# A change to a kernel

A Trainium2 kernel in raw Bass. Each change is traced through the code before it is run; then its result is given, and at the end why.

## The inputs

From the reference program:

~~~python
kernel_name = 'mk_adj_preln_d4_adj_r2_7ad782'
~~~

The reference program's inputs, by name, type and shape:

~~~text
x: float32 [3327, 256]
adj: float32 [3327, 3327]
L0_gnn_W: float32 [256, 256]
L0_gnn_b: float32 [256]
L1_gnn_weight: float32 [256, 256]
L2_gnn_W1: float32 [256, 64]
L2_gnn_W2: float32 [64, 64]
L2_gnn_W3: float32 [256, 64]
L2_gnn_U1: float32 [2, 256, 256]
L2_gnn_U2: float32 [2, 256, 256]
L2_gnn_U3: float32 [2, 256, 256]
L2_gnn_gamma: float32 [256]
L2_gnn_beta: float32 [256]
L3_gnn_t: float32 [1]
L3_gnn_weight: float32 [256, 256]
~~~

## The kernel

This version passes the check below. Parts that the changes do not touch are left out, as marked.

~~~python
from contextlib import ExitStack, contextmanager
import numpy as np
import concourse.bass as bass
from concourse import mybir
F32 = mybir.dt.float32
I32 = mybir.dt.int32
ALU = mybir.AluOpType
ACT = mybir.ActivationFunctionType
AX_X = mybir.AxisListType.X
P = 128
LN_EPS = 1e-5
CLIP = 1e-12
# ... lines 13 to 21 left out
SLOTS = 4
# ... lines 23 to 25 left out
AGG = (0, 7, 14, 20, 26)
# ... lines 27 to 30 left out
def phase_semaphores(nc, prefix=""):
    mine = []
    def new(name):
        mine.append(nc.alloc_semaphore(prefix + name))
        return mine[-1]
    yield new
    nc.clear_and_free_semaphores(mine)
    nc.all_engine_barrier()
def pipeline(eng, tiles, body, depth=2, lead=4):
    def static(u):
        body(u, u % 2, [0 <= u - k < tiles for k in range(depth + 1)])
    for u in range(lead):
        static(u)
    if tiles > lead:
        with eng.Fori(lead, tiles - 1, 2) as u:
            body(u, 0, [True] * (depth + 1))
            body(u + 1, 1, [True] * (depth + 1))
    for u in range(tiles, tiles + depth):
        static(u)
def between_floats(value):
    t = np.float32(3 * value)
    while True:
        t = np.nextafter(t, np.float32(np.inf))
        near = [np.float32(t / np.float32(3))]
        for _ in range(2):
# ... lines 56 to 62 stand in the diff
    D = xin.shape[1]
    DC = D // P
    A = A2.shape[0]
    CW = 512
    CHUNKS = [(c, min(CW, NP - c)) for c in range(0, NP, CW)]
    KC = len(CHUNKS)
    assert NT % 2 == 0 and DC == 2
    NPAD = N + 9
    ctx = ExitStack()
    with ctx:
        def sb(name, shape, dt=F32):
            return ctx.enter_context(nc.sbuf_tensor(name, shape, dt))
        x1_d = nc.dram_tensor("x1_d", [NP, D], F32).ap()
        x2_d = nc.dram_tensor("x2_d", [NP, D], F32).ap()
        x3_d = nc.dram_tensor("x3_d", [NP, D], F32).ap()
# ... lines 78 to 80 left out
        q0_d = nc.dram_tensor("q0_d", [NT, P, P], F32).ap()
        kq_d = nc.dram_tensor("kq_d", [NT, P, 2 * P], F32).ap()
        h3_d = nc.dram_tensor("h3_d", [NT, P, D], F32).ap()
        tiled = lambda d: d.rearrange("(t p) c -> t p c", p=P)
        xin_t, x1_t, x2_t, x3_t = (tiled(d) for d in (xin, x1_d, x2_d, x3_d))
        ident = sb("ident", [P, P])
        ones = sb("ones", [P, 2])
        wd = sb("wd", [P, DC, D])
        wkk = sb("wkk", [P, DC, P])
        wqq = sb("wqq", [P, DC, P])
        ua = sb("ua", [P, DC, 2 * D])
        ub = sb("ub", [P, DC, 2 * D])
        uc = sb("uc", [P, DC, 2 * D])
        bias0 = sb("bias0", [P, D])
# ... lines 95 to 98 left out
        expo = sb("expo", [P, NT])
        ln_const = sb("ln_const", [P, 3])
        rs = sb("rs", [P, NT])
        cs = sb("cs", [P, NT])
        cpart = sb("cpart", [P, 2, NT])
        d0 = sb("d0", [P, NT])
        d1 = sb("d1", [P, NT])
        dinf = sb("dinf", [P, NT], I32)
        zero = sb("zero", [P, NT])
        ir = sb("ir", [P, NT])
# ... lines 109 to 115 stand in the diff
        Hb = big[:, :, D:2 * D]
        Hc = sb("Hc", [P, NT, D])
        K2 = sb("K2", [P, NP])
        stat = sb("stat", [P, 2, 8])
        xt = sb("xt", [P, 2, D])
        xn = sb("xn", [P, 2, D])
        t0 = sb("t0", [P, 2, D])
        xo = sb("xo", [P, 2, 2 * D])
        t1 = xo[:, :, 0:D]
        cc = sb("cc", [P, 2, D])
        junk = sb("junk", [P, NP], mybir.dt.uint8)
        kq = sb("kq", [P, 2, 2 * P])
        hT = kq[:, 0].rearrange("p (c i) -> p c i", c=DC)
        qt = sb("qt", [P, 2, P])
        lg = ctx.enter_context(nc.psum_tensor("lg", [P, 2, 512], F32))
        tr = ctx.enter_context(nc.psum_tensor("tr", [P, 2, 512], F32))
        banks = [ctx.enter_context(nc.psum_tensor(f"bank{i}", [P, 512], F32)) for i in range(4)]
        agg, axp, misc, dense = banks
        def ln_act(act, sems, idx, par, src, dst, func):
            ln_a, ln_p = sems
            nc.scalar.activation(junk[:, 0:D], src, ACT.Copy, accum_out=stat[:, par, 0:1]).then_inc(ln_a, 1)
            act.wait_ge(ln_p, 5 * idx + 1)
            act.wait_ge(ln_a, 2 * idx + 1)
            nc.scalar.activation(junk[:, 0:D], src, ACT.Square, bias=stat[:, par, 1:2],
                                 accum_out=stat[:, par, 2:3]).then_inc(ln_a, 1)
            act.wait_ge(ln_p, 5 * idx + 5)
            act.wait_ge(ln_a, 2 * idx + 2)
            return nc.scalar.activation(dst, src, func, bias=stat[:, par, 5:6], scale=stat[:, par, 4:5])
# ... lines 144 to 156 left out
        with phase_semaphores(nc) as s:
            loaded, idz, made, w12, cdone = (s(n) for n in (
                "c_loaded", "c_ident_zero", "c_made", "c_w12", "c_copied"))
            with nc.Block() as block:
                @block.sync
                def _(sp):
                    chunked = lambda w: w.rearrange("(c p) f -> p c f", p=P)
                    loads = [(wkk[:, :, 0:A], chunked(A3)), (wkk[:, :, A:2 * A], chunked(A3)), (a1t, A1T.rearrange("a (c p) -> a c p", p=P)),
                             (a2, A2), (ua[:], chunked(UA)), (ub[:], chunked(UB)), (uc[:], chunked(UC)),
                             (bias0[:], b0.partition_broadcast(P)), (gam[:], gamma.partition_broadcast(P)),
                             (bet[:], beta.partition_broadcast(P)), (tb[:], tin.partition_broadcast(P))]
                    for dst, src in loads:
                        sp.dma_start(dst, src).then_inc(loaded, 16)
                    sp.wait_ge(loaded, 16 * len(loads))
                @block.gpsimd
                def _(pool):
                    nc.gpsimd.memset(ident[:], 0.0).then_inc(idz, 1)
                    nc.gpsimd.memset(ones[:], 1.0)
                    nc.gpsimd.memset(expo[:], -0.5)
                    for i, value in enumerate((-1.0 / D, 1.0 / D, LN_EPS)):
                        nc.gpsimd.memset(ln_const[:, i:i + 1], value)
                    nc.gpsimd.memset(zero[:], 0.0)
                    pool.wait_ge(idz, 1)
                    nc.gpsimd.affine_select(out=ident[:], in_=ident[:], compare_op=ALU.not_equal, fill=1.0, base=0,
                                            pattern=[[-1, P]], channel_multiplier=1).then_inc(made, 1)
                @block.tensor
                def _(pe):
                    pe.wait_ge(loaded, 16 * 11)
                    for c in range(DC):
                        last = nc.tensor.matmul(misc[:, c * A:(c + 1) * A], a1t[:, c, :], a2, start=True, stop=True)
                    last.then_inc(w12, 1)
                @block.vector
                def _(dve):
                    dve.wait_ge(w12, 1)
                    for half in range(2):
                        nc.vector.tensor_copy(wqq[:, :, half * A:(half + 1) * A],
                                              misc[:, 0:DC * A].rearrange("p (c a) -> p c a", c=DC)).then_inc(cdone, 1)
                    dve.wait_ge(loaded, 16 * 11)
                    nc.vector.tensor_scalar(omt[:], tb[:], -1.0, 1.0, ALU.mult, ALU.add).then_inc(cdone, 1)
# ... lines 196 to 418 stand in the diff
            PT = [ab(f"PT{k}", [P, 2, max(WIDE[k::2]) * P]) for k in range(2)]
            junk_y = ab("junk_y", [P, D], mybir.dt.uint8)
            junk_x = ab("junk_x", [P, D], mybir.dt.uint8)
            stat3 = ab("stat3", [P, 2, 8])
# ... lines 423 to 481 left out
            with phase_semaphores(nc, "att_") as s:
                adj_in = [s(f"adj_in{k}") for k in range(SLOTS)]
# ... lines 484 to 493 left out
                tr_done, pt_copied = s("tr_done"), s("pt_copied")
                agg_part, agg_copied = s("agg_part"), s("agg_copied")
                ax_part, ax_copied = s("ax_part"), s("ax_copied")
                tp_done, tp_copied = s("tp_done"), s("tp_copied")
                ua_done, ub_done, uc_done, qk_done = s("ua_done"), s("ub_done"), s("uc_done"), s("qk_done")
                zt_copied, v_copied, xo_copied, kq_copied = s("zt_copied"), s("v_copied"), s("xo_copied"), s("kq_copied")
                t_ready, z_step, zg_done, y1_done = s("t_ready"), s("z_step"), s("zg_done"), s("y1_done")
                y_ready, c_ready, x_step, x3_done = s("y_ready"), s("c_ready"), s("x_step"), s("x3_done")
# ... lines 502 to 508 stand in the diff
                init, bracketed = s("bracket_step"), s("bracketed")
                with nc.Block() as block:
                    @block.sync
                    def _(sp):
                        def load_chunk(n, k):
                            j0, j1 = AGG[k], AGG[k + 1]
                            sp.dma_start(adj[:, j0:j1], adjT[n % NT, :, j0:j1]).then_inc(adj_in[k], 16)
                        def load_q(t):
                            src = q0_d[t] if t < NT else kq_d[t - NT, :, P:2 * P]
                            sp.dma_start(qt[:, t % 2], src).then_inc(q_in[t % 2], 16)
                        for k in range(SLOTS):
# ... lines 520 to 522 left out
                        for i in range(rounds):
# ... lines 524 to 526 left out
                            if ahead is not None and ahead >= 2 and ahead != NT and ahead != NT + 1:
                                sp.wait_ge(lg_done, SLOTS * (ahead - 1))
# ... lines 529 to 560 left out
                            if i == NT:
                                for q in range(2):
                                    sp.wait_ge(kq_out[q], 16 * (early // 2))
                                sp.wait_ge(lg_done, SLOTS * NT)
                                sp.dma_start(K2[:, 0:early * P].rearrange("p (t i) -> p t i", i=P),
# ... lines 566 to 568 left out
                            if X == NT - 1:
                                for q in range(2):
                                    sp.wait_ge(xo_out[q], 16 * (NT // 2))
                                sp.dma_start(Hc[:], xo_d[:, :, D:2 * D].rearrange("t p c -> p t c")).then_inc(hc_in, 16)
                            if i == NT + LAG:
                                sp.wait_ge(uc_done, NT)
                                sp.wait_ge(ub_done, NT)
                                sp.dma_start(w3, Wg3.rearrange("(c p) f -> p c f", p=P)).then_inc(w3_in, 16)
                            if second(X):
                                sp.wait_ge(x3_done, X - NT + 1)
                                sp.dma_start(x3_t[X - NT], x3b[:, X % 2]).then_inc(x3_out[X % 2], 16)
                            W = last_at(i)
                            if W is not None and W < kept:
# ... lines 582 to 592 stand in the diff
                    def _(pe):
                        mm = nc.tensor.matmul
                        def values(t, k):
                            pe.wait_ge(pt_copied, SLOTS * t + k + 1)
# ... lines 597 to 601 left out
                            for h in range(2):
                                for i in range(WIDE[k]):
                                    j = h * HALF + BLK[k] + i
                                    last = mm(axp[:, 0:D], PT[k % 2][:, h, i * P:(i + 1) * P], Hc[:, j],
                                              start=(k == 0 and h == 0 and i == 0),
                                              stop=(k == SLOTS - 1 and h == 1 and i == WIDE[k] - 1))
                            last.then_inc(ax_part, 1)
                        def turn(t, k):
                            if k == 0:
                                pe.wait_ge(probs_ready, t + 1)
                            if SLOTS * t + k >= 1:
                                pe.wait_ge(pt_copied, SLOTS * t + k)
                            for h in range(2):
                                for i in range(WIDE[k]):
                                    c0 = (h * HALF + BLK[k] + i) * P
                                    last = nc.tensor.transpose(tr[:, h, i * P:(i + 1) * P], E[:, t % 3, c0:c0 + P], ident[:])
                            last.then_inc(tr_done, 1)
# ... lines 619 to 649 left out
                        for i in range(rounds):
                            L, T, X = score_at(i), turn_at(i), post_at(i)
# ... lines 652 to 975 left out
                    def _(dve):
# ... lines 977 to 993 left out
                        def find(t, ahead):
# ... lines 995 to 1035 left out
                            with dve.Fori(0, more):
# ... lines 1037 to 1052 left out
                                V_.match_replace(U[:], mark[:], U[:], MARKED).then_inc(rnd, 1)
# ... lines 1054 to 1060 left out
                                dve.reg_alu(open_rows[0], open_rows[0], NP, ALU.mult)
# ... lines 1062 to 1066 left out
                            V_.reciprocal(rz[:, t % 4:t % 4 + 1], mass[:, 0:1]).then_inc(search, 1)
                            V_.scalar_tensor_tensor(out=e, in0=U[:, 0:N], scalar=0.0, in1=e,
                                                    op0=ALU.is_le, op1=ALU.mult).then_inc(probs_ready, 1)
                            dve.wait_ge(search, count[0] + 1)
                        for i in range(rounds):
                            F, S = exp_at(i), search_at(i)
                            if F is not None:
# ... lines 1074 to 1081 stand in the diff
    x = np.asarray(inputs["x"])
    adj = np.asarray(inputs["adj"])
    n, d = x.shape
    nt = -(-n // P)
    nt += nt % 2
    n_pad = nt * P
    xp = np.zeros((n_pad, d), np.float32)
    xp[:n] = x
    ap = np.zeros((n_pad, n_pad), np.float32)
    ap[:n, :n] = adj
    adjT = np.ascontiguousarray(ap.reshape(nt, P, nt, P).transpose(0, 3, 2, 1))
    w = {k: np.asarray(v) for k, v in inputs.items()}
# ... lines 1094 to 1100 stand in the diff
    }
    nc = bacc.Bacc("TRN2", target_bir_lowering=False, num_devices=1)
    args = {k: nc.dram_tensor(k, a.shape, mybir.dt.from_np(a.dtype), kind="ExternalInput").ap()
            for k, a in arrays.items()}
    out = nc.dram_tensor("out", (n_pad, d), F32, kind="ExternalOutput").ap()
    build(nc, n, out=out, **args)
    r = run_bass_kernel_spmd(nc, [arrays], core_ids=[0])
    return r.results[0]["out"][:n]
~~~

## The check

Each version is built for the chip and then run in the instruction-level simulator with its race detector on. The run must end, and the outputs must be finite and agree with the reference within bounds. A version can fail by a data race, a semaphore race, a deadlock, NaN or inf, wrong values, a read of memory that it has not written, or a refusal by the build. The simulator fills memory that was never written with NaN and refuses most reads of bytes that still belong to an earlier tile. The race detector takes semaphore waits and drains, with what follows from them, as order. Queue order serves between TensorE's matmuls and transposes, except in the row-tile case below; on another engine it does not order a compute instruction's write after an earlier compute instruction's read, whatever the distance. It also counts as data races, when nothing orders them, two engines on one PSUM bank and 32-partition quadrant, reads included; two matmuls from different row tiles of one tiling mode into one bank and quadrant; and two Pool instructions in which different Q7 cores both read or both write the same 16 partitions, the cores being counted from each operand's start partition. A wait on an engine's compute instruction covers its earlier compute instructions. Most reads of SBUF or PSUM bytes last written under another tensor's name are refused, padding included.

## Change 1, to the kernel above

~~~diff
--- before.py
+++ after.py
@@ -56,7 +56,7 @@
             near = [np.nextafter(near[0], np.float32(0))] + near + [np.nextafter(near[-1], np.float32(np.inf))]
         if all(np.float32(3) * e != t and 3 * float(e) != float(t) for e in near):
             return float(min(e for e in near if 3 * float(e) > float(t))), float(t)
-def build(nc, n_nodes, xin, adjR, adjT, W0T, b0, W1g, A1T, A2, A3, UA, UB, UC, gamma, beta, tin, Wg3, out):
+def build(nc, n_nodes, xin, adjT, W0T, b0, W1g, A1T, A2, A3, UA, UB, UC, gamma, beta, tin, Wg3, out):
     N = n_nodes
     NT = xin.shape[0] // P
     NP = NT * P
@@ -109,7 +109,7 @@
         ic = sb("ic", [P, NT])
         adj = sb("adj", [P, NT, P])
         E = sb("E", [P, 3, NP])
-        adj2 = [adj[:], E[:, 0].rearrange("p (j q) -> p j q", q=P)]
+        square = lambda ap: ap if len(ap.shape) == 3 else ap.rearrange("p (j q) -> p j q", q=P)
         a1t, a2 = adj[0:A, 0:DC, :], adj[0:A, DC, 0:A]
         big = sb("big", [P, NT, 2 * D])
         Ha = big[:, :, 0:D]
@@ -196,223 +196,360 @@
                 @block.scalar
                 def _(act):
                     act.wait_ge(cdone, 3)
-        def layer(name, src_t, rowsum=False, rhs=None, plus_self=True, evac=None, dst_t=None,
-                  nxt=None, weight=None, hnext=None, colsum=False):
-            two_stage = nxt is not None
-            use_adj = rowsum or rhs is not None
+        def layer(name, src_t, rhs, evac, dst_t, bufs):
+            attention = evac == "layer1"
+            later = lambda u, k: not isinstance(u, int) or u >= k
             with phase_semaphores(nc, name + "_") as s:
-                weight_in = s("weight_in")
                 adj_in = [s("adj_in0"), s("adj_in1")]
                 x_in = [s("x_in0"), s("x_in1")]
                 x_out = [s("x_out0"), s("x_out1")]
-                agg_done, agg_copied, summed = s("agg_done"), s("agg_copied"), s("col_summed")
+                q_out = [s("q_out0"), s("q_out1")]
+                agg_done, agg_copied = s("agg_done"), s("agg_copied")
                 pre, xnew = s("pre_added"), s("x_new")
-                normed, transposed, hT_ready, dense_done, dense_copied = (
-                    s("normed"), s("transposed"), s("hT_ready"), s("dense_done"), s("dense_copied"))
-                h_kept, rs_ready = s("h_kept"), s("rs_ready")
-                q_out = [s("q_out0"), s("q_out1")]
+                normed, transposed, hT_ready, dense_done, dense_copied, h_kept = (
+                    s("normed"), s("transposed"), s("hT_ready"), s("dense_done"), s("dense_copied"), s("h_kept"))
                 ln = (s("ln_act"), s("ln_pool"))
                 acc = banks[0:2]
-                xsrc = xt if evac is None else xn
                 with nc.Block() as block:
                     @block.sync
                     def _(sp):
                         def body(u, par, live):
-                            if live[0] and use_adj:
-                                if not isinstance(u, int) or u >= 2:
-                                    sp.wait_ge(agg_done, u - 1)
-                                    if colsum:
-                                        sp.wait_ge(summed, u - 1)
-                                src = adjR[u].rearrange("i (j q) -> i j q", q=P) if rowsum else adjT[u]
-                                sp.dma_start(adj2[par], src).then_inc(adj_in[par], 16)
+                            if live[0] and later(u, 2):
+                                sp.wait_ge(agg_done, u - 1)
+                                sp.dma_start(bufs[par], adjT[u]).then_inc(adj_in[par], 16)
                             if live[0]:
-                                if not isinstance(u, int) or u >= 2:
-                                    if evac is None:
-                                        sp.wait_ge(normed, u - 1)
-                                    else:
-                                        sp.wait_ge(xnew, u - 1)
+                                if later(u, 2):
+                                    sp.wait_ge(xnew, u - 1)
                                 sp.dma_start(xt[:, par], src_t[u]).then_inc(x_in[par], 16)
-                            if live[1] and evac is not None:
+                            if live[1]:
                                 sp.wait_ge(xnew, u)
                                 sp.dma_start(dst_t[u - 1], xn[:, 1 - par]).then_inc(x_out[1 - par], 16)
-                            if nxt == "attention" and live[3]:
+                            if attention and live[3]:
                                 sp.wait_ge(dense_copied, u - 2)
                                 sp.dma_start(q0_d[u - 3], qt[:, 1 - par]).then_inc(q_out[1 - par], 16)
-                        if weight is not None:
-                            sp.dma_start(wd[:], weight.rearrange("(c p) f -> p c f", p=P)).then_inc(weight_in, 16)
-                        pipeline(sp, NT, body, depth=3 if nxt == "attention" else 2)
-                        if evac is not None:
-                            for par in range(2):
-                                sp.wait_ge(x_out[par], 16 * (NT // 2))
-                        if nxt == "attention":
-                            for par in range(2):
+                        pipeline(sp, NT, body, depth=3)
+                        for par in range(2):
+                            sp.wait_ge(x_out[par], 16 * (NT // 2))
+                            if attention:
                                 sp.wait_ge(q_out[par], 16 * (NT // 2))
                     @block.tensor
                     def _(pe):
                         def body(u, par, live):
-                            if live[2] and two_stage:
+                            if live[2] and attention:
                                 pe.wait_ge(normed, u - 1)
-                                if not isinstance(u, int) or u >= 3:
+                                if later(u, 3):
                                     pe.wait_ge(hT_ready, u - 2)
                                 for c in range(DC):
                                     last = nc.tensor.transpose(misc[:, c * P:(c + 1) * P], cc[:, par, c * P:(c + 1) * P],
                                                                ident[:])
                                 last.then_inc(transposed, 1)
-                            if live[0] and rhs is not None:
-                                pe.wait_ge(adj_in[par], 8 * u + (16 if par == 0 else 8))
-                                if not isinstance(u, int) or u >= 2:
+                            if live[0]:
+                                if later(u, 2):
+                                    pe.wait_ge(adj_in[par], 8 * u + (0 if par == 0 else -8))
                                     pe.wait_ge(agg_copied, u - 1)
                                 for j in range(NT):
-                                    last = nc.tensor.matmul(acc[par][:, 0:D], adj2[par][:, j], rhs[:, j],
-                                                            start=(j == 0), stop=(j == NT - 1 and not plus_self))
-                                if plus_self:
+                                    last = nc.tensor.matmul(acc[par][:, 0:D], bufs[par][:, j], rhs[:, j],
+                                                            start=(j == 0), stop=(j == NT - 1 and not attention))
+                                if attention:
                                     last = nc.tensor.matmul(acc[par][:, 0:D], ident[:], rhs[:, u],
                                                             start=False, stop=True)
                                 last.then_inc(agg_done, 1)
-                            if live[2] and two_stage:
+                            if live[2] and attention:
                                 pe.wait_ge(hT_ready, u - 1)
-                                if not isinstance(u, int) or u >= 3:
+                                if later(u, 3):
                                     pe.wait_ge(dense_copied, u - 2)
                                 for c in range(DC):
-                                    if nxt == "dense":
-                                        last = nc.tensor.matmul(dense[:, 0:D], hT[:, c], wd[:, c],
-                                                                start=(c == 0), stop=(c == DC - 1))
-                                    else:
-                                        nc.tensor.matmul(dense[:, 0:P], wkk[:, c], hT[:, c],
-                                                         start=(c == 0), stop=(c == DC - 1))
-                                if nxt == "attention":
-                                    for c in range(DC):
-                                        last = nc.tensor.matmul(dense[:, P:2 * P], wqq[:, c], hT[:, c],
-                                                                start=(c == 0), stop=(c == DC - 1))
+                                    nc.tensor.matmul(dense[:, 0:P], wkk[:, c], hT[:, c],
+                                                     start=(c == 0), stop=(c == DC - 1))
+                                for c in range(DC):
+                                    last = nc.tensor.matmul(dense[:, P:2 * P], wqq[:, c], hT[:, c],
+                                                            start=(c == 0), stop=(c == DC - 1))
                                 last.then_inc(dense_done, 1)
-                        if weight is not None:
-                            pe.wait_ge(weight_in, 16)
                         pipeline(pe, NT, body)
                     @block.scalar
                     def _(act):
                         def body(u, par, live):
-                            if live[2] and two_stage:
+                            if live[2] and attention:
                                 act.wait_ge(transposed, u - 1)
-                                if not isinstance(u, int) or u >= 3:
+                                if later(u, 3):
                                     act.wait_ge(dense_done, u - 2)
                                 nc.scalar.activation(hT[:].rearrange("p c i -> p (c i)"), misc[:, 0:D],
                                                      ACT.Copy).then_inc(hT_ready, 1)
-                            if live[0] and evac is not None:
+                            if live[0]:
                                 act.wait_ge(agg_done, u + 1)
-                                if not isinstance(u, int) or u >= 2:
+                                if later(u, 2):
                                     act.wait_ge(xnew, u - 1)
-                                if evac == "layer0":
-                                    nc.scalar.activation(t0[:, par], acc[par][:, 0:D], ACT.Copy,
-                                                         scale=d0[:, bass.ds(u, 1)]).then_inc(agg_copied, 1)
-                                elif evac == "layer1":
+                                if attention:
                                     nc.scalar.activation(t0[:, par], acc[par][:, 0:D], ACT.Relu,
                                                          scale=d1[:, bass.ds(u, 1)]).then_inc(agg_copied, 1)
                                 else:
                                     nc.scalar.activation(t1[:, par], rhs[:, u], ACT.Copy, scale=omt[:])
                                     nc.scalar.activation(t0[:, par], acc[par][:, 0:D], ACT.Copy,
                                                          scale=tb[:]).then_inc(agg_copied, 1)
-                            if live[0] and two_stage:
-                                if evac is None:
-                                    act.wait_ge(x_in[par], 8 * u + (16 if par == 0 else 8))
-                                else:
-                                    act.wait_ge(xnew, u + 1)
-                                if not isinstance(u, int) or u >= 2:
+                            if live[0] and attention:
+                                act.wait_ge(xnew, u + 1)
+                                if later(u, 2):
                                     act.wait_ge(transposed, u - 1)
-                                    if nxt == "attention":
-                                        act.wait_ge(h_kept, u - 1)
-                                ln_act(act, ln, u, par, xsrc[:, par], cc[:, par], ACT.Relu).then_inc(normed, 1)
+                                    act.wait_ge(h_kept, u - 1)
+                                ln_act(act, ln, u, par, xn[:, par], cc[:, par], ACT.Relu).then_inc(normed, 1)
                         pipeline(act, NT, body)
                     @block.gpsimd
                     def _(pool):
                         def body(u, par, live):
-                            if live[0] and evac is not None:
+                            if live[0]:
                                 pool.wait_ge(x_in[par], 8 * u + (16 if par == 0 else 8))
-                                if not isinstance(u, int) or u >= 2:
+                                if later(u, 2):
                                     pool.wait_ge(x_out[par], 8 * u + (0 if par == 0 else -8))
-                                    if two_stage:
+                                    if attention:
                                         pool.wait_ge(normed, u - 1)
-                                if evac == "layer0":
-                                    nc.gpsimd.tensor_tensor(xt[:, par], xt[:, par], bias0[:], ALU.add).then_inc(pre, 1)
-                                    pool.wait_ge(pre, u + 1)
-                                    pool.wait_ge(agg_copied, u + 1)
-                                elif evac == "layer1":
-                                    pool.wait_ge(agg_copied, u + 1)
-                                else:
-                                    pool.wait_ge(agg_copied, u + 1)
+                                pool.wait_ge(agg_copied, u + 1)
+                                if not attention:
                                     nc.gpsimd.tensor_tensor(xt[:, par], xt[:, par], t1[:, par], ALU.add).then_inc(pre, 1)
                                     pool.wait_ge(pre, u + 1)
                                 nc.gpsimd.tensor_tensor(xn[:, par], xt[:, par], t0[:, par], ALU.add).then_inc(xnew, 1)
-                            if live[0] and two_stage:
+                            if live[0] and attention:
                                 ln_pool(pool, ln, u, par)
-                            if live[0] and nxt == "attention":
                                 pool.wait_ge(normed, u + 1)
                                 nc.gpsimd.tensor_copy(Hc[:, u], cc[:, par]).then_inc(h_kept, 1)
                         pipeline(pool, NT, body)
                     @block.vector
                     def _(dve):
                         def body(u, par, live):
-                            if live[0] and rowsum:
-                                dve.wait_ge(adj_in[par], 8 * u + (16 if par == 0 else 8))
-                                nc.vector.reduce_sum(rs[:, bass.ds(u, 1)], adj2[par].rearrange("i j q -> i (j q)"),
-                                                     axis=AX_X).then_inc(agg_done, 1)
-                            if live[0] and colsum:
-                                dve.wait_ge(adj_in[par], 8 * u + (16 if par == 0 else 8))
-                                if not isinstance(u, int) or u >= 2:
-                                    dve.wait_ge(csadd, u - 1)
-                                nc.vector.reduce_sum(cpart[:, par], adj2[par], axis=AX_X).then_inc(summed, 1)
-                                dve.wait_ge(summed, u + 1)
-                                if not isinstance(u, int) or u >= 1:
-                                    dve.wait_ge(csadd, u)
-                                if isinstance(u, int) and u == 0:
-                                    nc.vector.tensor_scalar(cs[:], cpart[:, par], 1.0, None, ALU.add).then_inc(csadd, 1)
-                                else:
-                                    nc.vector.tensor_tensor(cs[:], cs[:], cpart[:, par], ALU.add).then_inc(csadd, 1)
-                            if live[2] and two_stage:
+                            if live[2] and attention:
                                 dve.wait_ge(dense_done, u - 1)
-                                if nxt == "attention":
-                                    if not isinstance(u, int) or u >= 4:
-                                        dve.wait_ge(q_out[par], 8 * (u - 2) + (0 if par == 0 else -8))
-                                    nc.vector.tensor_copy(K2[:, bass.ds((u - 2) * P, P)], dense[:, 0:P])
-                                    nc.vector.tensor_copy(qt[:, par], dense[:, P:2 * P]).then_inc(dense_copied, 1)
-                                elif evac is None:
-                                    nc.vector.tensor_copy(hnext[:, u - 2], dense[:, 0:D]).then_inc(dense_copied, 1)
-                                else:
-                                    nc.vector.tensor_scalar(hnext[:, u - 2], dense[:, 0:D], d1[:, bass.ds(u - 2, 1)], None,
-                                                            ALU.mult).then_inc(dense_copied, 1)
-                        csadd = s("cs_added")
+                                if later(u, 4):
+                                    dve.wait_ge(q_out[par], 8 * (u - 2) + (0 if par == 0 else -8))
+                                nc.vector.tensor_copy(K2[:, bass.ds((u - 2) * P, P)], dense[:, 0:P])
+                                nc.vector.tensor_copy(qt[:, par], dense[:, P:2 * P]).then_inc(dense_copied, 1)
                         pipeline(dve, NT, body)
-                        if rowsum:
-                            dve.wait_ge(agg_done, NT)
-                            nc.vector.tensor_scalar(rs[:], rs[:], 1.0, None, ALU.add).then_inc(agg_copied, 1)
-                            dve.wait_ge(agg_copied, 1)
-                        if colsum:
-                            dve.wait_ge(csadd, NT)
-                            nc.vector.tensor_scalar(cs[:], cs[:], CLIP, None, ALU.max).then_inc(csadd, 1)
-                            dve.wait_ge(csadd, NT + 1)
-                            nc.vector.reciprocal(ic[:], cs[:]).then_inc(csadd, 1)
-                            dve.wait_ge(csadd, NT + 2)
         xz = sb("xz", [P, 2, D])
-        layer("rowsum", xin_t, rowsum=True, nxt="dense", weight=W0T, hnext=Ha)
-        with phase_semaphores(nc) as s:
-            powd, fin = s("n_pow"), s("n_fin")
+        with phase_semaphores(nc, "front_") as s:
+            RING = 4
+            ring = [square(adj[:])] + [square(E[:, k]) for k in range(RING - 1)]
+            w1 = K2[:, 0:DC * D].rearrange("p (c f) -> p c f", c=DC)
+            part = xn[:, :, 0:P]
+            acc = banks[0:2]
+            rsum = tr[:, 0]
+            w_in, first_in = s("w_in"), s("first_in")
+            adj_in = [s(f"adj_in{k}") for k in range(RING)]
+            x_in, x_out = [s("x_in0"), s("x_in1")], [s("x_out0"), s("x_out1")]
+            ln = (s("ln_act"), s("ln_pool"))
+            normed, transposed, hT_ready = s("normed"), s("transposed"), s("hT_ready")
+            dense_done, dense_copied = s("dense_done"), s("dense_copied")
+            reduced, rs_done, rs_copied, powd = s("reduced"), s("rs_done"), s("rs_copied"), s("powd")
+            agg_done, agg_copied = s("agg_done"), s("agg_copied")
+            col_part, col_done, fin = s("col_part"), s("col_done"), s("fin")
+            pre, xnew = s("pre_added"), s("x_new")
+            sweeps = NT + NT - 1
+            hTf = kq[:, 0]
+            def blocks(n):
+                return (0, NT) if n < NT else (n - NT + 1, NT)
             with nc.Block() as block:
+                @block.sync
+                def _(sp):
+                    def load_adj(n):
+                        j0, j1 = blocks(n)
+                        sp.dma_start(ring[n % RING][:, j0:j1], adjT[n % NT, :, j0:j1]).then_inc(adj_in[n % RING], 16)
+                    def load_x(m):
+                        sp.dma_start(xt[:, m % 2], xin_t[m % NT]).then_inc(x_in[m % 2], 16)
+                    load_x(0)
+                    load_adj(0)
+                    load_x(1)
+                    sp.dma_start(wd[:], W0T.rearrange("(c p) f -> p c f", p=P)).then_inc(w_in, 16)
+                    load_adj(1)
+                    load_adj(2)
+                    sp.dma_start(w1, W1g.rearrange("(c p) f -> p c f", p=P)).then_inc(w_in, 16)
+                    for t in range(NT):
+                        sp.wait_ge(normed, t + 1)
+                        load_x(t + 2)
+                        if t >= 1:
+                            sp.wait_ge(agg_done, t)
+                            sp.wait_ge(col_done, t)
+                        load_adj(t + 3)
+                    for u in range(NT):
+                        n = NT + u + 3
+                        if n < sweeps:
+                            sp.wait_ge(agg_done, NT + u)
+                            sp.wait_ge(col_done, NT + u)
+                            load_adj(n)
+                        if u >= 1:
+                            sp.wait_ge(xnew, u)
+                            sp.dma_start(x1_t[u - 1], xn[:, (u - 1) % 2]).then_inc(x_out[(u - 1) % 2], 16)
+                            if u + 1 < NT:
+                                load_x(NT + u + 1)
+                    for k in range(2):
+                        sp.wait_ge(agg_done, sweeps)
+                        sp.wait_ge(col_done, sweeps)
+                        sp.dma_start(ring[k], adjT[k]).then_inc(first_in, 16)
+                    sp.wait_ge(xnew, NT)
+                    sp.dma_start(x1_t[NT - 1], xn[:, (NT - 1) % 2]).then_inc(x_out[(NT - 1) % 2], 16)
+                    for q in range(2):
+                        sp.wait_ge(x_out[q], 16 * (NT // 2))
+                    sp.wait_ge(first_in, 32)
+                @block.tensor
+                def _(pe):
+                    mm = nc.tensor.matmul
+                    def turn(m):
+                        pe.wait_ge(normed, m + 1)
+                        if m >= 1:
+                            pe.wait_ge(hT_ready, m)
+                        for c in range(DC):
+                            last = nc.tensor.transpose(misc[:, c * P:(c + 1) * P], cc[:, m % 2, c * P:(c + 1) * P], ident[:])
+                        last.then_inc(transposed, 1)
+                    def project(m, weight):
+                        pe.wait_ge(hT_ready, m + 1)
+                        if m >= 1:
+                            pe.wait_ge(dense_copied, m)
+                        for c in range(DC):
+                            last = mm(dense[:, 0:D], hTf[:, c * P:(c + 1) * P], weight[:, c], start=(c == 0), stop=(c == DC - 1))
+                        last.then_inc(dense_done, 1)
+                    pe.wait_ge(w_in, 32)
+                    for t in range(NT + 1):
+                        u, v = t, t - 1
+                        if u < NT:
+                            turn(u)
+                            pe.wait_ge(reduced, u + 1)
+                            if u >= 1:
+                                pe.wait_ge(rs_copied, u)
+                            mm(rsum[:, 0:2], part[:, u % 2], ones[:], start=True, stop=True).then_inc(rs_done, 1)
+                        if v >= 0:
+                            pe.wait_ge(adj_in[v % RING], 16 * (v // RING + 1))
+                            if v >= 2:
+                                pe.wait_ge(agg_copied, v - 1)
+                            for j in range(v + 1):
+                                if j == v:
+                                    pe.wait_ge(dense_copied, v + 1)
+                                mm(acc[v % 2][:, 0:D], ring[v % RING][:, j], Ha[:, j], start=(j == 0), stop=False)
+                            mm(acc[v % 2][:, 0:D], ident[:], Ha[:, v], start=False, stop=True).then_inc(agg_done, 1)
+                        if u < NT:
+                            project(u, wd)
+                    for r in range(NT + 2):
+                        u, w = r, r - 2
+                        if w >= 0:
+                            turn(NT + w)
+                        if u < NT - 1:
+                            n = NT + u
+                            pe.wait_ge(adj_in[n % RING], 16 * (n // RING + 1))
+                            pe.wait_ge(agg_copied, n - 1)
+                            for j in range(u + 1, NT):
+                                last = mm(acc[u % 2][:, 0:D], ring[n % RING][:, j], Ha[:, j], start=(j == u + 1), stop=(j == NT - 1))
+                            last.then_inc(agg_done, 1)
+                        if w >= 0:
+                            project(NT + w, w1)
+                @block.scalar
+                def _(act):
+                    go = nc.scalar.activation
+                    def lift(m):
+                        act.wait_ge(transposed, m + 1)
+                        if m >= 1:
+                            act.wait_ge(dense_done, m)
+                        go(hTf, misc[:, 0:D], ACT.Copy).then_inc(hT_ready, 1)
+                    def normalise(m):
+                        if m < NT:
+                            act.wait_ge(x_in[m % 2], 16 * (m // 2 + 1))
+                        else:
+                            act.wait_ge(xnew, m - NT + 1)
+                        if m >= 2:
+                            act.wait_ge(transposed, m - 1)
+                        ln_act(act, ln, m, m % 2, (xt if m < NT else xn)[:, m % 2], cc[:, m % 2], ACT.Relu).then_inc(normed, 1)
+                    normalise(0)
+                    for t in range(NT + 1):
+                        u, v = t, t - 1
+                        if u < NT:
+                            lift(u)
+                        if u + 1 < NT:
+                            normalise(u + 1)
+                        if v >= 0:
+                            act.wait_ge(powd, v + 1)
+                            act.wait_ge(agg_done, v + 1)
+                            go(Hc[:, v], acc[v % 2][:, 0:D], ACT.Copy, scale=d0[:, v:v + 1]).then_inc(agg_copied, 1)
+                    for r in range(NT + 2):
+                        if r >= 2:
+                            lift(NT + r - 2)
+                        if r < NT:
+                            normalise(NT + r)
                 @block.gpsimd
                 def _(pool):
-                    nc.gpsimd.tensor_tensor(d0[:], rs[:], expo[:], ALU.pow).then_inc(powd, 1)
+                    tt = nc.gpsimd.tensor_tensor
+                    ln_pool(pool, ln, 0, 0)
+                    for u in range(NT):
+                        pool.wait_ge(rs_copied, u + 1)
+                        tt(d0[:, u:u + 1], rs[:, u:u + 1], expo[:, 0:1], ALU.pow).then_inc(powd, 1)
+                        if u + 1 < NT:
+                            ln_pool(pool, ln, u + 1, (u + 1) % 2)
+                    for u in range(NT):
+                        q = u % 2
+                        pool.wait_ge(x_in[q], 16 * ((NT + u) // 2 + 1))
+                        tt(xt[:, q], xt[:, q], bias0[:], ALU.add).then_inc(pre, 1)
+                        pool.wait_ge(pre, u + 1)
+                        pool.wait_ge(agg_copied, NT + u + 1)
+                        if u >= 2:
+                            pool.wait_ge(x_out[q], 16 * (u // 2))
+                            pool.wait_ge(normed, NT + u - 1)
+                        else:
+                            pool.wait_ge(rs_done, NT)
+                        tt(xn[:, q], xt[:, q], t0[:, q], ALU.add).then_inc(xnew, 1)
+                        ln_pool(pool, ln, NT + u, q)
                 @block.vector
                 def _(dve):
-                    nc.vector.tensor_scalar(dinf[:], rs[:], 0.0, None, ALU.is_equal).then_inc(fin, 1)
-                    nc.vector.tensor_scalar(ir[:], rs[:], CLIP, None, ALU.max).then_inc(fin, 1)
-                    dve.wait_ge(powd, 1)
-                    nc.vector.tensor_copy(d1[:], d0[:]).then_inc(fin, 1)
-                    dve.wait_ge(fin, 3)
-                    nc.vector.copy_predicated(d1[:], dinf[:], zero[:]).then_inc(fin, 1)
-                    nc.vector.reciprocal(ir[:], ir[:]).then_inc(fin, 1)
-                    for j in range(NT):
-                        nc.vector.tensor_scalar(Ha[:, j], Ha[:, j], d0[:, j:j + 1], None, ALU.mult).then_inc(fin, 1)
-                    dve.wait_ge(fin, 5 + NT)
-        layer("layer0", xin_t, rhs=Ha, evac="layer0", dst_t=x1_t, nxt="dense", weight=W1g, hnext=Hb, colsum=True)
-        layer("layer1", x1_t, rhs=Hb, evac="layer1", dst_t=x2_t, nxt="attention")
+                    V_ = nc.vector
+                    def reduce_rows(u):
+                        dve.wait_ge(adj_in[u % RING], 16 * (u // RING + 1))
+                        if u >= 2:
+                            dve.wait_ge(rs_done, u - 1)
+                        V_.reduce_sum(part[:, u % 2], ring[u % RING].rearrange("p j q -> p q j"), axis=AX_X).then_inc(reduced, 1)
+                    def columns(n):
+                        j0, j1 = (0, n + 1) if n < NT else blocks(n)
+                        dve.wait_ge(adj_in[n % RING], 16 * (n // RING + 1))
+                        V_.reduce_sum(cpart[:, n % 2, j0:j1], ring[n % RING][:, j0:j1], axis=AX_X).then_inc(col_part, 1)
+                        dve.wait_ge(col_part, n + 1)
+                        dve.wait_ge(col_done, n)
+                        V_.tensor_tensor(cs[:, j0:j1], cs[:, j0:j1], cpart[:, n % 2, j0:j1], ALU.add).then_inc(col_done, 1)
+                    V_.memset(cs[:], 1.0).then_inc(fin, 1)
+                    dve.wait_ge(fin, 1)
+                    reduce_rows(0)
+                    for t in range(NT + 1):
+                        if t >= 1:
+                            dve.wait_ge(powd, t)
+                            dve.wait_ge(dense_done, t)
+                            V_.tensor_scalar(Ha[:, t - 1], dense[:, 0:D], d0[:, t - 1:t], None, ALU.mult).then_inc(dense_copied, 1)
+                        if t < NT:
+                            dve.wait_ge(rs_done, t + 1)
+                            V_.tensor_scalar(rs[:, t:t + 1], rsum[:, 0:1], 1.0, None, ALU.add).then_inc(rs_copied, 1)
+                            if t + 1 < NT:
+                                reduce_rows(t + 1)
+                            columns(t)
+                    dve.wait_ge(rs_copied, NT)
+                    V_.tensor_scalar(dinf[:], rs[:], 0.0, None, ALU.is_equal).then_inc(fin, 1)
+                    V_.tensor_scalar(ir[:], rs[:], CLIP, None, ALU.max).then_inc(fin, 1)
+                    V_.tensor_copy(d1[:], d0[:]).then_inc(fin, 1)
+                    dve.wait_ge(fin, 4)
+                    V_.copy_predicated(d1[:], dinf[:], zero[:]).then_inc(fin, 1)
+                    V_.reciprocal(ir[:], ir[:]).then_inc(fin, 1)
+                    dve.wait_ge(fin, 6)
+                    for r in range(NT + 2):
+                        u, w = r, r - 2
+                        if u < NT:
+                            if u >= 2:
+                                dve.wait_ge(xnew, u - 1)
+                            dve.wait_ge(agg_copied, u + 1)
+                            if u < NT - 1:
+                                dve.wait_ge(agg_done, NT + u + 1)
+                                V_.scalar_tensor_tensor(out=t0[:, u % 2], in0=acc[u % 2][:, 0:D], scalar=d0[:, u:u + 1],
+                                                        in1=Hc[:, u], op0=ALU.mult, op1=ALU.add).then_inc(agg_copied, 1)
+                            else:
+                                V_.tensor_copy(t0[:, u % 2], Hc[:, u]).then_inc(agg_copied, 1)
+                        if w >= 0:
+                            dve.wait_ge(dense_done, NT + w + 1)
+                            V_.tensor_scalar(Hb[:, w], dense[:, 0:D], d1[:, w:w + 1], None, ALU.mult).then_inc(dense_copied, 1)
+                        if u < NT - 1:
+                            columns(NT + u)
+                    dve.wait_ge(col_done, sweeps)
+                    V_.tensor_scalar(cs[:], cs[:], CLIP, None, ALU.max).then_inc(fin, 1)
+                    dve.wait_ge(fin, 7)
+                    V_.reciprocal(ic[:], cs[:]).then_inc(fin, 1)
+                    dve.wait_ge(fin, 8)
+        layer("layer1", x1_t, rhs=Hb, evac="layer1", dst_t=x2_t, bufs=[square(adj[:]), square(E[:, 0])])
         with ExitStack() as att:
             ab = lambda name, shape, dt=F32: att.enter_context(nc.sbuf_tensor(name, shape, dt))
             U = ab("U", [P, NPAD])
@@ -502,7 +639,7 @@
                 ln_a, ln_p = s("ln_act"), s("ln_pool")
                 ln3_a, ln3_p, normed3 = s("ln3_act"), s("ln3_pool"), s("normed3")
                 tp3_done, hT3_ready, d3_done, h3_copied = s("tp3_done"), s("hT3_ready"), s("d3_done"), s("h3_copied")
-                w3_in, h3_in = s("w3_in"), s("h3_in")
+                w3_in, h3_in, next_in = s("w3_in"), s("h3_in"), s("next_in")
                 h3_out = [s("h3_out0"), s("h3_out1")]
                 max_ready, exp_done, probs_ready = s("max_ready"), s("exp_done"), s("probs_ready")
                 search, rnd, fixed_done, consts = s("search_step"), s("round_step"), s("fixed_done"), s("consts")
@@ -582,11 +719,16 @@
                                 sp.wait_ge(h3_copied, W + 1)
                                 sp.dma_start(h3_d[W], h3o[:, W % 2]).then_inc(h3_out[W % 2], 16)
                             if i == tiles + LATE:
+                                sp.wait_ge(agg_part, SLOTS * tiles)
+                                sp.dma_start(adj[:], adjT[0]).then_inc(next_in, 16)
+                                sp.wait_ge(tr_done, SLOTS * (tiles - 2))
+                                sp.dma_start(square(E[:, 1]), adjT[1]).then_inc(next_in, 16)
                                 for q in range(2):
                                     sp.wait_ge(h3_out[q], 16 * sum(b % 2 == q for b in spread))
                                 sp.wait_ge(agg_copied, tiles)
                                 sp.dma_start(Ha[:, 0:kept], h3_d[0:kept].rearrange("t p c -> p t c")).then_inc(h3_in, 16)
                         sp.wait_ge(h3_in, 16)
+                        sp.wait_ge(next_in, 32)
                         for q in range(2):
                             sp.wait_ge(x3_out[q], 16 * (NT // 2))
                     @block.tensor
@@ -1074,8 +1216,8 @@
                                 row_max(F)
                             if S is not None:
                                 find(S, None)
-        layer("layer3", x3_t, rhs=Ha, plus_self=False, evac="layer3",
-              dst_t=out.rearrange("(t p) c -> t p c", p=P))
+        layer("layer3", x3_t, rhs=Ha, evac="layer3", dst_t=out.rearrange("(t p) c -> t p c", p=P),
+              bufs=[square(adj[:]), square(E[:, 1])])
 def kernel(**inputs):
     from concourse import bacc
     from concourse.bass_utils import run_bass_kernel_spmd
@@ -1094,7 +1236,7 @@
     side = lambda a, b: np.ascontiguousarray(np.concatenate([a, b], axis=1))
     U1, U2, U3 = w["L2_gnn_U1"], w["L2_gnn_U2"], w["L2_gnn_U3"]
     arrays = {
-        "xin": xp, "adjR": ap.reshape(nt, P, n_pad), "adjT": adjT, "W0T": np.ascontiguousarray(w["L0_gnn_W"].T), "b0": w["L0_gnn_b"],
+        "xin": xp, "adjT": adjT, "W0T": np.ascontiguousarray(w["L0_gnn_W"].T), "b0": w["L0_gnn_b"],
         "W1g": w["L1_gnn_weight"], "A1T": np.ascontiguousarray(w["L2_gnn_W1"].T), "A2": w["L2_gnn_W2"],
         "A3": w["L2_gnn_W3"], "UA": side(U1[0], U2[0]), "UB": side(U1[1], U2[1]), "UC": side(U3[0], U3[1]),
         "gamma": w["L2_gnn_gamma"], "beta": w["L2_gnn_beta"], "tin": w["L3_gnn_t"], "Wg3": w["L3_gnn_weight"],
~~~

### Trace

1. Hunks in order.
 - `build` and `arrays` lose `adjR`.
 - `adj2` becomes the view helper `square`.
 - `layer` keeps only layer1 and layer3. Its first two adjacency tiles are now preloaded into `bufs`.
 - The rowsum, layer0 and normalising phases become one phase `front_`. It has a four-slot ring (`adj`, `E[:,0..2]`), `w1` in `K2`, `part` in `xn`, `rsum` in `tr`, two acc banks, `misc`, `dense`, and semaphores such as `agg_done`, `agg_copied`, `col_done`, `rs_copied`.
 - The attention phase gains `next_in` and two preloads.
 - The layer3 call passes `adj` and `E[:,1]`.

2. Sizes. `AGG` ends at 26 and chunks index `adj[:, j0:j1]`, so NT = 26 and sweeps = 51. No new SBUF tensor appears. `w1` takes 512 of `K2`'s 3328 floats. The front phase allocates about 31 semaphores, freed at its end, against the 256 on the core, of which some are reserved.

3. Values. `adjT[i,q,j,p]` holds row i·P+p, column j·P+q. `reduce_rows` sums j into `part[q,p]`, and the matmul with `ones` sums q, giving the row sum; `+1.0` follows. `columns` sums p into `cs[q,j]`, which starts at 1.0. Sweep one covers j ≤ v plus identity, scaled into `Hc`; sweep two covers j > u and adds `Hc`. Tile 25 has no second part and copies `Hc`. This matches the removed formula.

4. Ring reuse. At t=1, `load_adj(4)` writes slot 0 after `agg_done` ≥ 1 and `col_done` ≥ 1. The row reduction is earlier on VectorE than that column step, so it is covered. At t=25, `load_adj(28)` replaces tile 24 after `agg_done` ≥ 25. In the second loop at u, n = 29+u replaces n−4 = 25+u after `agg_done` ≥ 26+u. Each count is exact. These waits keep two loads of one slot from being in flight together, and each slot has its own semaphore.

5. `xt` and `xn`. `load_x(t+2)` follows `normed` ≥ t+1, so the final LN read of that slot is over. In the second sweep `load_x(NT+u+1)` follows `xnew` ≥ u. Pool's first two writes to `xn` wait `rs_done` ≥ 26, after every matmul has read `part`. Later ones wait `x_out` and `normed`. These close.

6. First-sweep progress. PE t=0 turns tile 0, sums rows and projects. VectorE then sets `rs` 0; Pool raises the power; VectorE at t=1 writes `Ha[:,0]`; PE at t=1 aggregates tile 0. SP at t=1 waits `agg_done` ≥ 1, which needs tile 1 (loaded at the start) and `normed` 2. No cycle appears. `misc`, `hTf`, `dense` and `rsum` each have a wait on the reader: `hT_ready`, `dense_done`, `dense_copied`, `rs_copied`.

7. Second-sweep progress. SP at u waits for aggregation 26+u−1, in PE round u−1. That round turns tile u−3, whose `xnew` needs an x load SP issued at iteration u−4. It does not wait on SP's present iteration, so no deadlock is seen.

8. `agg_copied` has two incrementing engines. ScalarE: `go(Hc[:, v], acc[v % 2]...).then_inc(agg_copied, 1)`, 26 times. VectorE: `scalar_tensor_tensor(...).then_inc(agg_copied, 1)`, from r=0. Does ScalarE's 26th increment come before VectorE's first?
 VectorE at r=0 waits `agg_copied` ≥ u+1 = 1 and `agg_done` ≥ 27. The 27th aggregation is PE n=26 (u=0), which waits `agg_copied` ≥ n−1 = 25. That proves only ScalarE copies v=0..24.
 ScalarE's copy v=25 waits `powd` 26 and `agg_done` 26, and it may run beside PE's n=26, which uses the other bank.

9. Look for another path ordering copy 25. VectorE's waits before r=0 are `powd`, `dense_done` ≥ 26, `rs_done`, `col_part`, `col_done`, `rs_copied`, `fin`; none comes from ScalarE's t=26 copy. PE's r=0 has no `turn`, as w = −2. `normalise(NT)` on ScalarE follows copy 25, but PE first needs its `normed` at r=2. Pool's `agg_copied` ≥ 27 needs `xnew` traffic that VectorE's r=0 does not wait on. No path orders them.

10. Follow it. PE n=27 (u=1) waits `agg_copied` ≥ 26 to overwrite `acc[1]`, the bank copy 25 reads. The total 26 is met either by 26 ScalarE increments or by 25 of them plus VectorE's u=0 increment. In the second case PE starts `acc[1]` with copy 25 possibly unread. The wait does not name which increment meets it. With usual timing the short copy finishes during n=26's 25 matmuls, so values would likely be right, but order is not established. The Trainium skill's page on the architecture says engines run independently and synchronise only through semaphores.

11. Are the other counters mixed? `dense_copied`, `col_done`, `xnew`, `fin` and `rs_copied` each have one engine. `agg_done` is PE alone. `w_in`, `first_in` and `next_in` are waited only at their full totals of 32.

12. `layer` preload. PE at u=2 waits `adj_in[0]` ≥ 16, at u=3 `adj_in[1]` ≥ 24−8 = 16: the first load of each slot. u=0 and u=1 need no wait, since SP waits `first_in` 32 or `next_in` 32 before the phase barrier. The `bufs` match: ring 0 and 1 are `adj` and `E[:,0]`; attention fills `adj` and `E[:,1]`.

13. Attention preload. With 52 tiles, slot 1 of `E` is last used by tile 49 = tiles−3, and `tr_done` ≥ SLOTS·50 covers its turn. `agg_part` ≥ SLOTS·tiles covers `adj`, and the following `agg_copied` wait already implies it, so no cycle is added. The definition of `tiles` is left out.

14. Operands. `scalar_tensor_tensor` has one PSUM input, and Pool touches only SBUF in the new lines. The riskiest finding is step 10: an unordered pair of increments that one threshold separates, present in the synchronisation itself on any schedule. The associated `acc[1]` overwrite is the same fault's data side. The forecast is a semaphore race on `agg_copied` at the hand-over between sweeps.

Verdict before the run: it fails with a semaphore race (chance of passing: 12 in 100).

### Result

The version failed with a semaphore race.

~~~text
SemaphoreRace: DVE (I-3537) increments semaphore 122:front_agg_copied from 26 to 27 and is not ordered after PE (I-1178)'s wait for it >= 26, which can be met by Activation (I-2120) (incremented it to 26) and also by this update: on hardware the wait may pass after either.
~~~

## Trying a fix

Steps 8 to 10 found it: VectorE's r=0 increment (26 to 27) is unordered against ScalarE's copy v=25 and PE's n=27 wait for 26. `dve.wait_ge(agg_copied, u + 1)` must count all 26 ScalarE increments plus VectorE's own u.

~~~diff
--- before.py
+++ after.py
@@ -533,5 +533,5 @@
                             if u >= 2:
                                 dve.wait_ge(xnew, u - 1)
-                            dve.wait_ge(agg_copied, u + 1)
+                            dve.wait_ge(agg_copied, NT + u)
                             if u < NT - 1:
                                 dve.wait_ge(agg_done, NT + u + 1)
~~~

VectorE's first increment now follows all 26 of ScalarE's, so PE's wait for 26 proves that copy 25 has read `acc[1]`. Later waits at 26+u count only VectorE's own finished increments besides. Copy 25 needs `powd` 26 and `agg_done` 26, both independent of round r=0, so no cycle arises; the last count is 51 of 52. Left-out `ln_pool` lines or a hidden second fault remain the main risk. Chance of passing: 86 in 100.

The patched version passed the check.

The run confirms that the new threshold satisfies the check; it was not run on a chip. The patch cures the fault: VectorE's first increment now follows ScalarE's last, so PE's unchanged wait can be met in one way only. It takes away one permitted overlap, since tile 0's second-sweep addition can no longer start beside the copy of tile 25. No other printed place needs mending. The left-out `ln_pool` lines named in the forecast caused no failure.

## Why change 1 failed

The rule, for increments of 1 such as these: an increment that a wait for at least a count does not count must be ordered after that wait, or after the increments that the wait counted. VectorE's first increment was ordered neither after PE's wait for 26 nor after ScalarE's 26th increment. In the earlier passing kernel each layer's `agg_copied` had one engine's increments, so a threshold there named its producer.

On a chip, PE could write a bank ScalarE still reads, which the Trainium skill's PSUM page calls a collision. Copy 25 has the time of 25 matmuls to finish, so actual harm is unlikely; it is possible, since no wait orders the copy before PE's write, but not run.

The trace in hindsight. The forecast was right, and steps 8 to 10 decided it. Step 2, "about 31 semaphores": the front phase creates 28. Step 9, "needs `xnew` traffic": Pool's u = 0 wait for 27 precedes its first `xnew` increment and needs none; the conclusion stands. The same step's list of VectorE's waits leaves out `adj_in`; those loads, of tiles up to 25, do not depend on copy 25, so no order comes from them. Step 13 rests on the left-out definition of `tiles`. The message shows Activation reaching 26 before VectorE's update in this run, which agrees with the usual timing in step 10; it reports no output values.

To carry over. When phases merge and a second engine starts incrementing a counter by 1, as the first does, check each wait at the hand-over: every increment of the second engine that the wait does not count must be ordered after the wait itself or after the increments that it counts. Otherwise the threshold does not tell which engine met it.
